# A change to a kernel

A Trainium2 kernel in raw Bass. Each change is traced through the code before it is run; then its result is given, and at the end why.

## The inputs

From the reference program:

~~~python
kernel_name = 'mk_conv_preact_d4_conv_nchw384_r4_a704d7'
~~~

The reference program's inputs, by name, type and shape:

~~~text
x: float32 [16, 96, 16, 16]
L0_conv_qkv_w: float32 [288, 96]
L0_conv_qkv_b: float32 [288]
L0_conv_proj_w: float32 [96, 96]
L0_conv_proj_b: float32 [96]
L0_conv_rpb_table: float32 [225, 12]
L0_conv_rel_index: int32 [64, 64]
L1_conv_w_qkv: float32 [96, 1152]
L1_conv_w_out: float32 [384, 96]
L1_conv_b_out: float32 [96]
L1_conv_pos_emb: float32 [15, 15]
L2_conv_w_dw: float32 [96, 1, 3, 3]
L2_conv_w_pw: float32 [96, 96, 1, 1]
L3_conv_q_w: float32 [96, 96]
L3_conv_q_gamma: float32 [96]
L3_conv_q_beta: float32 [96]
L3_conv_q_mean: float32 [96]
L3_conv_q_var: float32 [96]
L3_conv_k_w: float32 [96, 96]
L3_conv_k_gamma: float32 [96]
L3_conv_k_beta: float32 [96]
L3_conv_k_mean: float32 [96]
L3_conv_k_var: float32 [96]
L3_conv_v_w: float32 [96, 96]
L3_conv_v_gamma: float32 [96]
L3_conv_v_beta: float32 [96]
L3_conv_v_mean: float32 [96]
L3_conv_v_var: float32 [96]
L3_conv_p_w: float32 [96, 96]
L3_conv_p_gamma: float32 [96]
L3_conv_p_beta: float32 [96]
L3_conv_p_mean: float32 [96]
L3_conv_p_var: float32 [96]
~~~

## The kernel

This version passes the check below. Parts that the changes do not touch are left out, as marked.

~~~python
from contextlib import ExitStack
import numpy as np
import concourse.bass as bass
from concourse import mybir
F32 = mybir.dt.float32
BF16 = mybir.dt.bfloat16
I32 = mybir.dt.int32
ALU = mybir.AluOpType
ACT = mybir.ActivationFunctionType
AX = mybir.AxisListType
B, C, SIDE = 16, 96, 16
T = SIDE * SIDE
WIN, WT, NW = 8, 64, 4
HEADS, NP, NU, NH = 12, 3, 2, 2
# ... lines 15 to 24 left out
PAIR_COLS = 2 * WT
CONSTS = {}
_at = 0
for _name, _n in (("ident", 128), ("qmask0", NP), ("kmask0", NH), ("kmask1", NH), ("group_mean", C), ("ones", 128),
                  ("head_blocks", C), ("masks", 2 * WT), ("rows", 2), ("minus_half", 1), ("perm", NW * WT)):
# ... lines 30 to 32 left out
def constants():
    c = np.zeros((128, N_CONST), np.float32)
    p = np.arange(128)
    def put(name, value, rows=128):
        a, b = CONSTS[name]
        c[:rows, a:b] = value
    put("ident", np.eye(128))
    put("qmask0", (p[:, None] % 64 // (NH * HD0) == np.arange(NP)) * np.float32(HD0 ** -0.5))
# ... lines 41 to 43 left out
    put("group_mean", (ch[:, None] // GROUP == ch[None] // GROUP) / np.float32(GROUP * T), C)
# ... lines 45 to 49 left out
    m = np.zeros((2, WT, 2, WT), bool)
    for w in range(NW):
        m[w % 2, :, w // 2] = (ud & (w % 2 == 1)) | (lr & (w // 2 == 1))
    put("masks", m.reshape(128, 2 * WT) * np.float32(NEG))
    perm = np.zeros((WT, NW, WT))
    for w in range(NW):
        src = tok // WIN * WIN + (tok % WIN + w // 2 * 4) % WIN
        perm[WT - 1 - src, w, tok] = 1
    put("perm", perm.reshape(WT, NW * WT), WT)
    put("minus_half", -0.5)
    put("rows", np.stack([p, p + REL_LO], 1))
    return c
class Attention:
    def __init__(self, n, hd):
        self.n, self.hd = n, hd
# ... lines 65 to 74 stand in the diff
        return [i for i, use in enumerate(self.plan) if use[0] == "v"][j if self.wide else 0]
    def rank(self, i):
        return sum((use[0] == "v") == (self.plan[i][0] == "v") for use in self.plan[:i])
class AttentionSems:
    def __init__(self, sem, n):
        self.xn_ready = sem(f"l{n}_xn_ready")
        self.qk_ready = sem(f"l{n}_qk_ready")
        self.v_ready = sem(f"l{n}_v_ready")
        self.evac_a = sem(f"l{n}_evac_a")
        self.evac_b = sem(f"l{n}_evac_b")
        self.scores_ready = sem(f"l{n}_scores_ready")
        self.scores_free = sem(f"l{n}_scores_free")
        self.biased = sem(f"l{n}_biased")
        self.maxed = sem(f"l{n}_maxed")
        self.shifted = sem(f"l{n}_shifted")
        self.inverted = sem(f"l{n}_inverted")
        self.transposed = sem(f"l{n}_transposed")
        self.probsT_sb = sem(f"l{n}_probsT_sb")
        self.pv_done = sem(f"l{n}_pv_done")
        self.divided = sem(f"l{n}_divided")
        self.turned = sem(f"l{n}_turned")
        self.heads_sb = sem(f"l{n}_heads_sb")
        self.out_ready = sem(f"l{n}_out_ready")
        self.y_ready = sem(f"l{n}_y_ready")
        self.residual = sem(f"l{n}_residual")
def build(nc, a, out):
    ctx = ExitStack()
    with ctx:
        ctx.enter_context(nc.allow_non_contiguous_dma(reason="small weights and tables, loaded once"))
        def sb(name, shape, dt=F32):
            return ctx.enter_context(nc.sbuf_tensor(name, shape, dt))
        def sem(name):
# ... lines 107 to 114 stand in the diff
        x = sb("x", [C, B * T])
        cst = sb("cst", [128, N_CONST])
        def const(name, rows=128):
            lo, hi = CONSTS[name]
            return cst[0:rows, lo:hi]
        ident = const("ident")
        ones = const("ones")
        w0_raw = sb("w0_raw", [C, 3, C])
        w0T = sb("w0T", [128, 2 * 128 + C])
        b0_qk = sb("b0_qk", [128, 2])
        b0_q = sb("b0_q", [128, NP])
        b0_k = sb("b0_k", [128, NH])
        b0_v = sb("b0_v", [C, 1])
        p0_raw = sb("p0_raw", [C, C])
        p0T = sb("p0T", [128, C])
# ... lines 130 to 138 left out
        p1 = sb("p1", [128, NP, C])
# ... lines 140 to 172 left out
        xn = [sb(f"xn{i}", [128, T]) for i in range(2)]
        q0 = [sb(f"q0_{i}", [128, NP, T]) for i in range(2)]
        k0 = [sb(f"k0_{i}", [128, NW, NH, WT]) for i in range(2)]
        v0 = [sb(f"v0_{i}", [128, NW, NP * NU, NH * (HD0 + 1)]) for i in range(2)]
        q1 = [sb(f"q1_{i}", [128, NP, T]) for i in range(2)]
        k1 = [sb(f"k1_{i}", [128, NP, NW, NH, WT]) for i in range(2)]
        v1 = [sb(f"v1_{i}", [128, NW, NP * NU, NH * (HD1 + 1)]) for i in range(2)]
        probs = [sb(f"probs{i}", [128, NP * NU, WT]) for i in range(4)]
        row_max = [sb(f"row_max{i}", [128, NP * NU]) for i in range(4)]
        probsT = [sb(f"probsT{i}", [128, NP * 128]) for i in range(4)]
        inv_sum = [sb(f"inv_sum{i}", [128, 2 * HEADS]) for i in range(2)]
        headsN = [sb(f"headsN{i}", [128, INNER]) for i in range(2)]
        heads0 = [sb(f"heads0_{i}", [128, T]) for i in range(2)]
        heads1 = [sb(f"heads1_{i}", [128, NP, T]) for i in range(2)]
        act_first_exp = sb("act_first_exp", [128, 1])
        y_attn = sb("y_attn", [C, T])
        pad = [sb(f"pad{i}", [C, SIDE + 2, 2, SIDE + 2]) for i in range(2)]
        conv = [sb(f"conv{i}", [C, 2 * SIDE, SIDE]) for i in range(2)]
        xn3 = sb("xn3", [C, 2 * T])
        spike_in = sb("spike_in", [128, 2 * T], BF16)
        relu3 = [sb(f"relu3_{i}", [C, 3, 2 * T]) for i in range(2)]
        qkv3 = [sb(f"qkv3_{i}", [C, 3, 2 * T], BF16) for i in range(2)]
        relu_a = sb("relu_a", [C, 2 * T])
        rounded_a = sb("rounded_a", [C, 2 * T])
        rounded = sb("rounded", [C, 2 * T])
# ... lines 198 to 201 left out
        spike_a = sb("spike_a", [128, 2 * T], BF16)
        y3 = sb("y3", [C, 2 * T])
        y_out = [sb(f"y_out{i}", [C, 2 * T]) for i in range(2)]
# ... lines 205 to 216 left out
        gn_step = sem("gn_step")
# ... lines 218 to 220 left out
        L0, L1 = Attention(0, HD0), Attention(1, HD1)
        L0.s, L1.s = AttentionSems(sem, 0), AttentionSems(sem, 1)
        N_X = 4
        def wait(eng, s, v):
            if not (isinstance(v, int) and v <= 0):
                return eng.wait_ge(s, v)
        def x_of(s, n=1):
            return x[:, bass.ds(s * T, n * T)]
# ... lines 229 to 232 left out
        def x_in_of(L, s):
            return (x_turned if L.wide else x)[:, bass.ds(s * T, T)]
# ... lines 235 to 238 left out
        def shifted_pieces(image_like, turned):
            half = WIN // 2
            rolled = turned.rearrange("c (b y x) -> c b y x", b=2, x=WIN)
            pieces = []
            for rows, rows_rolled in ((slice(half, SIDE), slice(0, SIDE - half)), (slice(0, half), slice(SIDE - half, SIDE))):
                lines = image_like.rearrange("c (y x) -> c y x", x=SIDE)[:, rows]
# ... lines 245 to 250 left out
        def _(sp):
# ... lines 252 to 254 left out
            for i in range(N_X):
                sp.dma_start(x[:, i * n * T:(i + 1) * n * T].rearrange("c (b t) -> c b t", t=T),
# ... lines 257 to 266 left out
        def first_loads():
            yield w0_raw[:, :, :], a["L0_conv_qkv_w"].rearrange("(t o) i -> o t i", o=C)
            bias_qk = a["L0_conv_qkv_b"].rearrange("(t p u e) -> u p e t", t=3, p=NP, u=NU)[:, :, :, 0:2]
            for u in range(NU):
                for p in range(NP + 1):
                    at_ = u * 64 + p * NH * HD0
                    yield b0_qk[at_:at_ + NH * HD0, :], bias_qk[u, p % NP]
# ... lines 274 to 276 left out
        def late_loads():
            yield w1[0:C, :], a["L1_conv_w_qkv"]
            yield p1[:, :, :], a["L1_conv_w_out"].rearrange("(p r) c -> r p c", p=NP)
# ... lines 280 to 298 left out
        zero_buffers = [w0T[:, :], p0T[C:, :], *(t[C:, :] for t in xn), *(t[C:, :] for t in heads0),
# ... lines 300 to 316 left out
        def dve_prepare(dve):
# ... lines 318 to 330 left out
            lo = CONSTS["rows"][0]
# ... lines 332 to 339 left out
            step(nc.vector.tensor_tensor(bias1[:, :, :], ps_mix[:, 0:2 * WT].rearrange("p (j k) -> p j k", j=2),
# ... lines 341 to 343 left out
            for u in range(NU):
                step(nc.vector.tensor_copy(
                    w0T[0:C, 0:256].rearrange("c (t u r) -> c u t r", t=2, u=NU)[:, u, :, 0:48].rearrange("c t (p e) -> c t p e", p=NP),
                    bank[0][0:C, 0:2 * C].rearrange("c (t p u e) -> c u t p e", t=2, p=NP, u=NU)[:, u]))
            step(nc.vector.tensor_copy(w0T[0:C, 256:], bank[0][0:C, 2 * C:3 * C]))
            dve.wait_ge(pe_prep, PE_P0)
            step(nc.vector.tensor_copy(p0T[0:C, :], bank[1][0:C, 0:C]))
# ... lines 351 to 354 left out
            def bias_banks(first, end):
                for i in range(first, end):
# ... lines 357 to 359 left out
                    src = bank[2 + i][0:WT, 0:n * 3 * HEADS].rearrange("q (k part g) -> q g k part", k=n, part=3)
# ... lines 361 to 381 left out
            w3 = bank[1][0:C, C:5 * C]
# ... lines 383 to 388 left out
            step(nc.vector.tensor_scalar(q_mean[:, 2:3], bank[0][0:C, 0:1], 1.0 / (C * C), 1e-5, ALU.mult, ALU.max))
# ... lines 390 to 400 left out
            step(nc.vector.tensor_copy(pwT[:, :], bank[0][0:C, C:2 * C]))
# ... lines 402 to 405 left out
        def pe_prepare(pe):
            pe.wait_ge(table_in, TABLE_IN)
            pe.wait_ge(pos_in, 16 * WIN)
            for w in range(NW):
                for yb in range(2):
                    for xb in range(2):
# ... lines 412 to 414 left out
                        last = nc.tensor.matmul(block44(ps_mix[c * WT:(c + 1) * WT, j * WT:(j + 1) * WT], yb, xb),
                                                const("perm", WT)[:, w * WT:(w + 1) * WT],
                                                block44(pos[:, :], yb, xb ^ (w // 2)), start=True, stop=True)
            last.then_inc(pe_prep, 1)
            pe.wait_ge(w_in, W_IN)
            for t in range(3):
                last = nc.tensor.transpose(bank[0][0:C, t * C:(t + 1) * C], w0_raw[:, t, :], ident[0:C, 0:C])
            last.then_inc(pe_prep, 1)
            nc.tensor.transpose(bank[1][0:C, 0:C], p0_raw[:, :], ident[0:C, 0:C]).then_inc(pe_prep, 1)
            pe.wait_ge(dve_prep, done["onehot"])
            for i, k0_ in enumerate(range(0, WT, BIAS_KEYS)):
# ... lines 426 to 428 left out
                for k in range(k0_, min(k0_ + BIAS_KEYS, WT)):
                    for t, n in ((0, REL_LO), (1, REL - REL_LO)):
                        sel = onehot[0:n, t, :].rearrange("r (q k) -> r q k", k=WT)[:, :, k]
                        last = nc.tensor.matmul(bank[2 + i][0:WT, (k - k0_) * 3 * HEADS:(k - k0_ + 1) * 3 * HEADS],
                                                sel, table_parts[0:n, t, :, :], start=(t == 0), stop=(t == 1))
                last.then_inc(pe_prep, 1)
            pe.wait_ge(dve_prep, done["pw_u"])
            nc.tensor.transpose(bank[0][0:C, C:2 * C], pw_u[:, :], ident[0:C, 0:C]).then_inc(pe_prep, 1)
        def pe_late_weights(pe):
            pe.wait_ge(dve_prep, done["pw_abs"])
            for j in range(4):
                last = nc.tensor.transpose(bank[1][0:C, (1 + j) * C:(2 + j) * C], w3_raw[:, j, :], ident[0:C, 0:C])
            last.then_inc(pe_prep, 1)
            nc.tensor.matmul(bank[0][0:C, 0:1], ones[0:C, 0:C], pw_abs[:, :], start=True, stop=True).then_inc(pe_prep, 1)
        STEPS = 8
        SPAN = T // 2
        HB = B // 2
        def gn_count(layer, half):
            return layer * 2 + half + 1
        def dve_stats(dve, layer, s, n=1):
            for j in range(n):
                nc.vector.bn_stats(stats[:, bass.ds((s + j) * 6, 6)], (x_turned if layer == 1 else x)[:, bass.ds((s + j) * T, T)]).then_inc(stat, 1)
        def dve_group_norm(dve, layer, half):
            n = [(gn_count(layer, half) - 1) * STEPS]
            def step(ins):
                n[0] += 1
                ins.then_inc(gn_step, 1)
                dve.wait_ge(gn_step, n[0])
            dve.wait_ge(stat, layer * B + (half + 1) * HB)
# ... lines 458 to 466 left out
            dve.wait_ge(gn_pe, gn_count(layer, half))
            step(nc.vector.tensor_scalar(gn_mean[:, of], ps_mix[0:C, 0:HB], float(SPAN), None, ALU.mult))
            step(nc.vector.tensor_scalar(gn_negmean[:, of], gn_mean[:, of], -1.0, None, ALU.mult))
            step(nc.vector.tensor_tensor(gn_m2[:, :], gn_mean[:, of], gn_mean[:, of], ALU.mult))
            step(nc.vector.tensor_tensor(gn_var[:, :], ps_mix[0:C, HB:2 * HB], gn_m2[:, :], ALU.subtract))
        def pool_group_norm(pool, layer, half):
            n = gn_count(layer, half)
            of = slice(half * HB, (half + 1) * HB)
            pool.wait_ge(gn_step, n * STEPS)
# ... lines 476 to 481 left out
        def gn_ready(eng, layer, half):
            eng.wait_ge(gn_done, 2 * gn_count(layer, half))
        def pe_group_norm(pe, layer, half):
            pe.wait_ge(gn_step, (gn_count(layer, half) - 1) * STEPS + 4)
            nc.tensor.matmul(ps_mix[0:C, 0:2 * HB], const("group_mean", C), gn_in[:, :], start=True, stop=True).then_inc(gn_pe, 1)
        def bank_of(L, parity, i):
            b = (i + parity * len(L.plan)) % 2
            before = sum(L.plan[j][2] for j in range(i) if (j + parity * len(L.plan)) % 2 == b)
            return b, before
        def evacs(L, parity):
            tot = [0, 0]
            for i, use in enumerate(L.plan):
                tot[(i + parity * len(L.plan)) % 2] += use[2]
            return tot
        def evac_before(L, s, parity, b):
            both = evacs(L, 0)[b] + evacs(L, 1)[b]
            if isinstance(s, int):
                return s // 2 * both + (evacs(L, 0)[b] if s % 2 else 0)
            return s.pair * both + (evacs(L, 0)[b] if parity else 0)
        class Sample:
            def __init__(self, pair, parity):
                self.pair, self.parity = pair, parity
            def __add__(self, n):
                return self.pair * 2 + (self.parity + n)
            __radd__ = __add__
            def __mul__(self, n):
                return self.pair * (2 * n) + self.parity * n
            __rmul__ = __mul__
            def shift(self, n):
                return Sample(self.pair + (self.parity + n) // 2, (self.parity + n) % 2)
        def moved(s, n):
            return s + n if isinstance(s, int) else s.shift(n)
        def parity(s):
            return s % 2 if isinstance(s, int) else s.parity
        def win_count(s, w):
            return s * NW + (w + 1)
# ... lines 518 to 521 left out
        def evacuated(eng, L, s, i):
            par = parity(s)
            b, before = bank_of(L, par, i)
            eng.wait_ge(evac_sem(L, par, i), evac_before(L, s, par, b) + before + L.plan[i][2])
        def pe_qkv(pe, L, s, i0, i1):
            par = parity(s)
            if i0 == 0:
                pe.wait_ge(L.s.xn_ready, s + 1)
            for i in range(i0, i1):
                kind, j, _ = L.plan[i]
                b, before = bank_of(L, par, i)
                wait(pe, evac_sem(L, par, i), evac_before(L, s, par, b) + before)
                o = ps_qkv[b]
                if kind != "v":
                    w = w1 if L.wide else w0T
                    for half in {"q": (0,), "k": (1,), "qk": (0, 1)}[kind]:
                        col = half * (INNER if L.wide else 128) + j * 128
                        last = nc.tensor.matmul(o[:, half * T:(half + 1) * T], w[:, col:col + 128], xn[par][:, :],
                                                start=True, stop=True)
                    last.then_inc(L.s.qk_ready, 1)
                    continue
                n = NP * NU * L.hd
                w_v = (w1[:, 2 * INNER:3 * INNER] if L.wide else w0T[:, 256:]).rearrange("i (g h d) -> i h g d", h=NH, d=L.hd)
                windows = range(2 * j, 2 * j + 2) if L.wide else range(NW)
                for at_, w in enumerate(windows):
                    for h in range(NH):
                        last = nc.tensor.matmul(o[h * WT:(h + 1) * WT, at_ * n:(at_ + 1) * n], xn[par][:, w * WT:(w + 1) * WT],
                                                w_v[:, h], start=True, stop=True)
                last.then_inc(L.s.v_ready, 1)
        def pe_scores(pe, L, s, j):
            if j == 0:
                for i in L.qk_indices():
                    evacuated(pe, L, s, i)
            free = wait(pe, L.s.biased, win_count(s, 2 * j - 1))
            if free is not None:
                free.then_inc(L.s.scores_free, 1)
            par = parity(s)
            for p in range(NP):
                for c in range(2):
                    w = 2 * j + c
                    for u in range(NU):
                        rows = slice(u * 64, (u + 1) * 64)
                        q = (q1 if L.wide else q0)[par][rows, p, w * WT:(w + 1) * WT]
                        k = k1[par][rows, p, w, :, :] if L.wide else k0[par][rows, w, :, :]
                        one = nc.tensor.matmul(ps_scores[u][c * WT:(c + 1) * WT, p * 128:(p + 1) * 128], q, k,
                                               start=True, stop=True)
                        if p == NP - 1 and c == 1:
# ... lines 569 to 577 stand in the diff
            par, n = parity(s), NH * (L.hd + 1)
            if L.wide:
                evacuated(pe, L, s, L.v_index(j))
                wait(pe, L.s.divided, pair_count(s, j - 1))
            elif j == 0:
                evacuated(pe, L, s, L.v_index(0))
                wait(pe, L.s.divided, s * 1)
            for g in range(NP * NU):
                p, u = g // NU, g % NU
                for c in range(2):
                    at_ = (0 if L.wide else j * NP * NU * n) + g * n
                    v = (v1 if L.wide else v0)[par][:, 2 * j + c, g, :]
                    last = nc.tensor.matmul(ps_heads[c * WT:(c + 1) * WT, at_:at_ + n],
                                            probsT[2 * j + u][:, p * 128 + c * WT:p * 128 + (c + 1) * WT], v,
                                            start=True, stop=True)
            last.then_inc(L.s.pv_done, 1)
        def head_count(L, s, j):
            return pair_count(s, j) if L.wide else s + 1
        def heads_before(L, s, j, n):
# ... lines 597 to 615 stand in the diff
                    last = nc.tensor.matmul(o, p1[:, p, :], heads1[parity(s)][:, p, :], start=(p == 0), stop=(p == NP - 1))
            else:
                last = nc.tensor.matmul(o, p0T[:, :], image_of_windows(heads0[parity(s)][:, :]), start=True, stop=True)
            last.then_inc(L.s.out_ready, 1)
        def act_norm(act, L, s):
            act.wait_ge(gn_done, 2 * gn_count(L.n, 0))
            if isinstance(s, int) and s < 2 and L.n:
                act.wait_ge(L0.s.v_ready, (B - 1 + s) * L0.v_uses)
            wait(act, L.s.v_ready, s * L.v_uses - L.v_uses)
            src = x_in_of(L, s) if L.wide else windows_of_image(x_in_of(L, s))
            dst = xn[parity(s)][0:C, :]
            nc.scalar.activation(dst if L.wide else dst.rearrange("c (b y x) -> c b y x", b=2, x=WIN), src, ACT.Identity,
                                 bias=gn_shift[:, bass.ds(s * 1, 1)],
                                 scale=gn_rstd[:, bass.ds(s * 1, 1)]).then_inc(L.s.xn_ready, 1)
# ... lines 630 to 643 stand in the diff
            wait(act, L.s.residual, s * 4)
            nc.scalar.activation(y_attn[:, :], ps_mix[0:C, 0:T], ACT.Identity,
                                 bias=(p1_b if L.wide else p0_b)[:, 0:1]).then_inc(L.s.y_ready, 1)
        def evac_q(eng, L, s, i, j, slot):
            par = parity(s)
            b, _ = bank_of(L, par, i)
            if L.wide:
                src, dst = ps_qkv[b][:, 0:T], q1[par][:, j, :]
                if eng == "act":
                    return nc.scalar.activation(dst, src, ACT.Copy, scale=HD1 ** -0.5)
                return nc.vector.tensor_scalar(dst, src, HD1 ** -0.5, None, ALU.mult)
            src, dst = ps_qkv[b][:, 0:T], q0[par][:, slot, :]
            lo = CONSTS["qmask0"][0] + slot
            scale, bias = cst[:, lo:lo + 1], b0_q[:, slot:slot + 1]
            if eng == "act":
                return nc.scalar.activation(dst, src, ACT.Identity, scale=scale, bias=bias)
            return nc.vector.tensor_scalar(dst, src, scale, bias, ALU.mult, ALU.add)
        def evac_k(eng, L, s, i, j, h):
            par = parity(s)
            b, _ = bank_of(L, par, i)
            src = by_window(ps_qkv[b][:, T:2 * T])
# ... lines 665 to 672 left out
            if eng == "act":
                return nc.scalar.activation(dst, src, ACT.Identity, scale=scale, bias=bias)
            return nc.vector.tensor_scalar(dst, src, scale, bias, ALU.mult, ALU.add)
        def evac_v(eng, L, s, i, j, h):
            par = parity(s)
            b, _ = bank_of(L, par, i)
            rows, n = slice(h * WT, (h + 1) * WT), (2 if L.wide else NW) * NP * NU
            src = ps_qkv[b][rows, 0:n * L.hd].rearrange("k (g d) -> k g d", d=L.hd)
            dst = (v1 if L.wide else v0)[par][rows, 2 * j:2 * j + (2 if L.wide else NW), :, h * (L.hd + 1):h * (L.hd + 1) + L.hd]
            dst = dst.rearrange("k w g d -> k (w g) d")
            return nc.scalar.copy(dst, src) if eng == "act" else nc.vector.tensor_copy(dst, src)
        def evacuate(eng, who, L, s, i, first=0, end=99):
            kind, j, _ = L.plan[i]
            if kind == "v":
                todo = [lambda h=h: evac_v(who, L, s, i, j, h) for h in range(NH)]
            else:
                todo = []
                if kind != "k":
                    todo += [lambda h=h: evac_q(who, L, s, i, j, h) for h in range(L.slots)]
                if kind != "q":
                    todo += [lambda h=h: evac_k(who, L, s, i, j, h) for h in range(NH)]
            if first == 0 and kind == "v":
                eng.wait_ge(L.s.v_ready, s * L.v_uses + (L.rank(i) + 1))
                wait(eng, L.s.pv_done, pair_count(s, -3))
            elif first == 0:
                eng.wait_ge(L.s.qk_ready, s * L.qk_uses + (L.rank(i) + 1))
                wait(eng, L.s.scores_ready, s * NW - NW)
            for one in todo[first:end]:
                one().then_inc(evac_sem(L, parity(s), i), 1)
        def dve_bias(dve, L, s, w):
            dve.wait_ge(L.s.scores_ready, win_count(s, w))
            wait(dve, L.s.transposed, win_count(s, w - 4))
            if isinstance(s, int) and s == 0 and L.n:
                dve.wait_ge(L0.s.transposed, win_count(B - 1, w))
            out, scores = probs[w][:, :, :], ps_scores[w % 2][:, 0:NP * NH * WT].rearrange("r (g k) -> r g k", k=WT)
            if L.wide:
                b = bias1[:, w // 2, :].unsqueeze(1).broadcast_to([128, NP * NH, WT])
            else:
                out, scores = (t.rearrange("r (p h) k -> r p (h k)", p=NP) for t in (out, scores))
                b = bias0[:, :, :].rearrange("r (p u h) k -> r u p (h k)", p=NP, u=NU)[:, w % 2]
            nc.vector.tensor_tensor(out, scores, b, ALU.add).then_inc(L.s.biased, 1)
# ... lines 714 to 724 stand in the diff
            groups = HEADS if L.wide else 2 * HEADS
            src = ps_heads[:, 0:groups * (L.hd + 1)].rearrange("q (g d) -> q g d", g=groups)
            dst = head_buffer(L, s, j)[:, 0:groups * L.hd].rearrange("q (g d) -> q g d", g=groups)
            inv = inv_sum[j if L.wide else parity(s)][:, 0:groups]
            nc.vector.reciprocal(inv, src[:, :, L.hd]).then_inc(L.s.inverted, 1)
            dve.wait_ge(L.s.inverted, head_count(L, s, j))
            nc.vector.tensor_tensor(dst, src[:, :, 0:L.hd], inv.unsqueeze(2).broadcast_to([128, groups, L.hd]),
                                    ALU.mult).then_inc(L.s.divided, 1)
        def dve_new_x(dve, L, s):
            dve.wait_ge(L.s.residual, s * 4 + 4)
            dve_stats(dve, L.n + 1, s)
        def by_row(r):
            return r[:, :].unsqueeze(2).broadcast_to([128, NP * NU, WT])
        def pool_shift(pool, L, s, w):
            pool.wait_ge(L.s.maxed, win_count(s, w))
            nc.gpsimd.tensor_tensor(probs[w][:, :, :], probs[w][:, :, :], by_row(row_max[w]),
                                    ALU.subtract).then_inc(L.s.shifted, 1)
        def pool_residual(pool, L, s):
            pool.wait_ge(L.s.y_ready, s + 1)
            pool.wait_ge(gn_done, 2 * gn_count(L.n, 0))
            y = shifted_pieces(x_of(s), y_attn[:, :]) if L.wide else shifted_pieces(y_attn[:, :], x_in_of(L1, s))
            for (straight, turned), (old, new) in zip(y, shifted_pieces(x_of(s), x_in_of(L1, s))):
                if L.wide:
                    nc.gpsimd.tensor_tensor(old, turned, new, ALU.add).then_inc(L.s.residual, 1)
                else:
                    nc.gpsimd.tensor_tensor(new, straight, old, ALU.add).then_inc(L.s.residual, 1)
        def pair_at(s, j):
            return moved(s, j // 2), j % 2
        def pe_sample(pe, L, s, prev, nxt, nxt2):
            pe_scores(pe, L, s, 1)
            if prev:
# ... lines 756 to 769 stand in the diff
            if nxt and L.wide:
                pe_qkv(pe, L, moved(s, 1), L.v_index(1), L.v_index(1) + 1)
            pe_transpose(pe, L, s, 2)
# ... lines 773 to 818 stand in the diff
            for w in (2, 3):
                pool_shift(pool, L, s, w)
            if prev == 2:
                pool_residual(pool, L, moved(s, -2))
            if nxt:
                for w in (0, 1):
                    pool_shift(pool, L, moved(s, 1), w)
        def attention_loop(eng, L, body, half_norm):
            body(eng, L, 0, 0, True, True)
            if half_norm:
                half_norm(eng, L.n, 1)
            body(eng, L, 1, 1, True, True)
            if eng is nc.scalar:
                gn_ready(eng, L.n, 1)
            with eng.Fori(0, B // 2 - 2) as i:
                for par in range(2):
                    body(eng, L, Sample(i + 1, par), 2, True, True)
            if half_norm:
                half_norm(eng, L.n + 1, 0)
            body(eng, L, B - 2, 2, True, False)
# ... lines 839 to 845 stand in the diff
            pe_group_norm(pe, layer, half)
        def pe_last(pe, L):
            pe_out(pe, L, B - 2)
            if L.wide:
                pe_turn(pe, L, B - 1, 0)
            pe_turn(pe, L, B - 1, 1)
            pe_out(pe, L, B - 1)
        def act_last(act, L):
            act_out(act, L, B - 2)
            if L.wide:
                act_heads(act, L, B - 1, 0)
            act_heads(act, L, B - 1, 1)
            act_out(act, L, B - 1)
        def pe_first(pe, L, before):
            if before:
                pe_values(pe, before, B - 1, 1)
            last_qk = L.qk_indices()[-1] + 1
            pe_qkv(pe, L, 0, 0, last_qk)
            if before:
# ... lines 865 to 871 stand in the diff
                evacuate(act, "act", L, 0, i)
# ... lines 873 to 879 stand in the diff
                dve_heads(dve, before, B - 1, 1)
            evacuate(dve, "dve", L, 0, L.v_index(0))
            dve_scores(dve, L, 0, 0)
            if L.wide:
                evacuate(dve, "dve", L, 0, L.v_index(1))
            if before:
                dve_new_x(dve, before, B - 2)
                dve_new_x(dve, before, B - 1)
        def pool_first(pool, L, before):
            if before:
                pool_residual(pool, before, B - 2)
            for w in (0, 1):
                pool_shift(pool, L, 0, w)
            if before:
                pool_residual(pool, before, B - 1)
        PAIRS = B // 2
        N2 = 2 * T
# ... lines 897 to 914 left out
        def act_pad(act, j, par):
            for k in range(2):
                s = j * 2 + k
                act.wait_ge(gn_done, 2 * gn_count(2, 0))
                nc.scalar.activation(pad[par][:, 1:SIDE + 1, k, 1:SIDE + 1], image(x_of(s)), ACT.Identity,
                                     bias=gn_shift[:, bass.ds(s, 1)], scale=gn_rstd[:, bass.ds(s, 1)]).then_inc(l2_norm, 1)
        def tap_of(par, t):
            rows = pad[par][:, :, :, :].rearrange("c y b x -> c (y b) x")
            return rows[:, t // 3 * 2:t // 3 * 2 + 2 * SIDE, t % 3:t % 3 + SIDE]
        DVE_TAPS = 9 - PE_TAPS
        def dve_depthwise(dve, j, par):
            dve.wait_ge(l2_norm, j * 2 + 2)
            wait(dve, l2_pw, j - 1)
# ... lines 928 to 935 left out
        def pe_pointwise(pe, j, par):
            pe.wait_ge(l2_norm, j * 2 + 2)
            wait(pe, l2_y, j - 1)
            o = bank[par][0:C, :].rearrange("c (y x) -> c y x", x=SIDE)
# ... lines 940 to 942 left out
            nc.tensor.matmul(bank[par][0:C, :], pwT[:, :], conv[par][:, :, :].rearrange("c y x -> c (y x)"),
                             start=False, stop=True).then_inc(l2_pw, 1)
        def act_l2_out(act, j, par):
            act.wait_ge(l2_pw, j + 1)
            wait(act, l2_res, j - 1)
            nc.scalar.copy(y_out[par][:, :].rearrange("c (b y x) -> c y b x", b=2, x=SIDE),
                           bank[par][0:C, :].rearrange("c (y b x) -> c y b x", b=2, x=SIDE)).then_inc(l2_y, 1)
        def pool_l2_residual(pool, j, par):
            pool.wait_ge(l2_y, j + 1)
            pool.wait_ge(gn_done, 2 * gn_count(2, 0))
# ... lines 953 to 956 left out
        def act_l2(act, j, par, nxt, nxt2):
            act_l2_out(act, j, par)
            if nxt2:
                act_pad(act, j + 2, par)
        def dve_l2(dve, j, par, nxt, nxt2):
            if nxt:
                dve_depthwise(dve, j + 1, 1 - par)
            if not (isinstance(j, int) and j == 0):
                dve_l2_stats(dve, j - 1)
            if not nxt:
                dve_l2_stats(dve, j)
        def pool_l2(pool, j, par, nxt, nxt2):
            pool_l2_residual(pool, j, par)
        def pe_l2(pe, j, par, nxt, nxt2):
            if nxt:
                pe_pointwise(pe, j + 1, 1 - par)
        l3 = {n: sem("l3_" + n) for n in ("norm", "spike_a0", "spike", "qkv", "relu", "round_a", "round",
                                          "turned", "turned_sb", "kv", "kv_step", "attn", "relu_a", "round_b",
# ... lines 975 to 977 left out
        def act_l3_norm(act, j, par):
            wait(act, l3["spike_a0"], j * 1)
            for k in range(2):
                s = j * 2 + k
                act.wait_ge(gn_done, 2 * gn_count(3, 0))
                nc.scalar.activation(xn3[:, k * T:(k + 1) * T], x_of(s), ACT.Relu, bias=gn_shift[:, bass.ds(s, 1)],
                                     scale=gn_rstd[:, bass.ds(s, 1)]).then_inc(l3["norm"], 1)
        def dve_l3_spike(dve, j, par):
# ... lines 986 to 988 left out
            wait(dve, l3["qkv"], j * 3)
            nc.vector.tensor_scalar(spike_in[0:C, :], rounded[:, :], ROUND, None, ALU.subtract).then_inc(l3["spike"], 1)
        def pe_l3_qkv(pe, j, par):
            pe.wait_ge(l3["spike"], j + 1)
            wait(pe, l3["relu"], j * 3)
            if isinstance(j, int) and j == 0:
                pe.wait_ge(l2_y, PAIRS)
            for i in range(3):
                for part in range(3):
                    last = nc.tensor.matmul(bank[i][0:C, :], w3_parts[:, part, i * C:(i + 1) * C], spike_in[:, :],
                                            start=(part == 0), stop=(part == 2))
                last.then_inc(l3["qkv"], 1)
        def act_l3_relu(act, j, par):
            for i in range(3):
                act.wait_ge(l3["qkv"], j * 3 + (i + 1))
                if i == 0:
                    wait(act, l3["round"], j * 3 - 3)
                nc.scalar.activation(relu3[par][:, i, :], bank[i][0:C, :], ACT.Relu, bias=bn_b[:, i:i + 1],
                                     scale=bn_s4[:, i:i + 1]).then_inc(l3["relu"], 1)
        def dve_l3_round(dve, j, par):
            for i in range(3):
# ... lines 1010 to 1012 left out
                if i == 0:
                    wait(dve, l3["attn"], j - 1)
                nc.vector.tensor_scalar(qkv3[par][:, i, :], relu3[par][:, i, :], ROUND, None, ALU.subtract).then_inc(l3["round"], 1)
        turned = bank[3][:, :].bitcast(BF16)[:, 0:8 * C].rearrange("t (k b c) -> t k b c", k=2, c=C)
        def pe_l3_turn(pe, j, par):
            pe.wait_ge(l3["round"], j * 3 + 3)
            wait(pe, l3["turned_sb"], j)
            for k in range(2):
                for b in range(4):
                    last = nc.tensor.transpose(turned[:, k, b, :], qkv3[par][:, 1 + k, b * 128:(b + 1) * 128], ident_b[:, :])
            last.then_inc(l3["turned"], 1)
        def act_l3_turn(act, j, par):
            act.wait_ge(l3["turned"], j + 1)
            wait(act, l3["kv"], j)
            nc.scalar.copy(kvT[:, :, :, :], turned).then_inc(l3["turned_sb"], 1)
        def pe_l3_kv(pe, j, par):
            pe.wait_ge(l3["turned_sb"], j + 1)
            wait(pe, l3["kv_step"], j * 4)
            for b in range(4):
                last = nc.tensor.matmul(bank[4][0:C, b // 2 * C:(b // 2 + 1) * C], kvT[:, 0, b, :], kvT[:, 1, b, :],
                                        start=(b % 2 == 0), stop=(b % 2 == 1))
            last.then_inc(l3["kv"], 1)
        def dve_l3_kv(dve, j, par):
# ... lines 1036 to 1041 left out
            step(nc.vector.tensor_tensor(kv[:, :, :], bank[4][0:C, 0:2 * C].rearrange("d (b e) -> d b e", b=2),
                                         const("head_blocks", C).unsqueeze(1).broadcast_to([C, 2, C]), ALU.mult))
            wait(dve, l3["attn"], j)
# ... lines 1045 to 1047 left out
        def pe_l3_attn(pe, j, par):
            pe.wait_ge(l3["kv_step"], j * 4 + 4)
            wait(pe, l3["relu_a"], j)
            for b in range(2):
                for part in range(2):
                    last = nc.tensor.matmul(bank[5][0:C, b * T:(b + 1) * T], kv_parts[:, part, b, :],
                                            qkv3[par][:, 0, b * T:(b + 1) * T], start=(part == 0), stop=(part == 1))
            last.then_inc(l3["attn"], 1)
        def act_l3_attn(act, j, par):
            act.wait_ge(l3["attn"], j + 1)
            wait(act, l3["round_b"], j)
            nc.scalar.activation(relu_a[:, :], bank[5][0:C, :], ACT.Relu, scale=ATTN_SCALE).then_inc(l3["relu_a"], 1)
        def dve_l3_attn(dve, j, par):
            dve.wait_ge(l3["relu_a"], j + 1)
            wait(dve, l3["spike_a"], j)
            nc.vector.tensor_scalar(rounded_a[:, :], relu_a[:, :], 4.0, ROUND, ALU.min, ALU.add).then_inc(l3["round_b"], 1)
            dve.wait_ge(l3["round_b"], j + 1)
            wait(dve, l3["proj"], j)
            nc.vector.tensor_scalar(spike_a[0:C, :], rounded_a[:, :], ROUND, None, ALU.subtract).then_inc(l3["spike_a"], 1)
        def pe_l3_proj(pe, j, par):
            pe.wait_ge(l3["spike_a"], j + 1)
            wait(pe, l3["y"], j)
            for part in range(3):
                last = nc.tensor.matmul(bank[6][0:C, :], w3_parts[:, part, 3 * C:4 * C], spike_a[:, :],
                                        start=(part == 0), stop=(part == 2))
            last.then_inc(l3["proj"], 1)
        def act_l3_proj(act, j, par):
            act.wait_ge(l3["proj"], j + 1)
            wait(act, l3["out"], j)
            nc.scalar.activation(y3[:, :], bank[6][0:C, :], ACT.Identity, bias=bn_b[:, 3:4],
                                 scale=bn_s4[:, 3:4]).then_inc(l3["y"], 1)
        def pool_l3_out(pool, j, par):
            pool.wait_ge(l3["y"], j + 1)
            wait(pool, stored[par], j * 8 - par * 8)
            pool.wait_ge(gn_done, 2 * gn_count(3, 0))
            nc.gpsimd.tensor_tensor(y_out[par][:, :], y3[:, :], x_pair(j), ALU.add).then_inc(l3["out"], 1)
        def sp_l3(sp, j, par, nxt, nxt2):
# ... lines 1085 to 1087 left out
        def pe_l3(pe, j, par, nxt, nxt2):
            pe_l3_attn(pe, j, par)
            if nxt:
                pe_l3_turn(pe, j + 1, 1 - par)
                pe_l3_kv(pe, j + 1, 1 - par)
            if nxt2:
                pe_l3_qkv(pe, j + 2, par)
            pe_l3_proj(pe, j, par)
        def act_l3(act, j, par, nxt, nxt2):
            if nxt2:
                act_l3_norm(act, j + 2, par)
            act_l3_attn(act, j, par)
            if nxt:
                act_l3_turn(act, j + 1, 1 - par)
            if nxt2:
                act_l3_relu(act, j + 2, par)
            act_l3_proj(act, j, par)
        def dve_l3(dve, j, par, nxt, nxt2):
            if nxt2:
                dve_l3_spike(dve, j + 2, par)
            dve_l3_attn(dve, j, par)
            if nxt:
                dve_l3_kv(dve, j + 1, 1 - par)
            if nxt2:
                dve_l3_round(dve, j + 2, par)
        def pool_l3(pool, j, par, nxt, nxt2):
            pool_l3_out(pool, j, par)
        @block.vector
        def _(dve):
# ... lines 1117 to 1123 left out
            dve_first(dve, L0, None)
            attention_loop(dve, L0, dve_sample, dve_group_norm)
            dve_first(dve, L1, L0)
            attention_loop(dve, L1, dve_sample, dve_group_norm)
            dve_heads(dve, L1, B - 1, 1)
            dve_depthwise(dve, 0, 0)
            dve_new_x(dve, L1, B - 2)
            dve_new_x(dve, L1, B - 1)
# ... lines 1132 to 1139 left out
        def _(pe):
# ... lines 1141 to 1148 left out
            pe_first(pe, L0, None)
            attention_loop(pe, L0, pe_sample, pe_attention_norm)
            pe_first(pe, L1, L0)
            attention_loop(pe, L1, pe_sample, pe_attention_norm)
            pe_values(pe, L1, B - 1, 1)
            pe_last(pe, L1)
# ... lines 1155 to 1162 left out
        def _(act):
            act.wait_ge(table_in, TABLE_IN)
            nc.scalar.activation(act_first_exp[:, :], cst[:, 0:1], ACT.Exp).then_inc(first_exp, 1)
            act.wait_ge(dve_prep, done["all"])
            act.wait_ge(late_in, LATE_IN)
            act_first(act, L0, None)
            attention_loop(act, L0, act_sample, None)
            act_first(act, L1, L0)
            attention_loop(act, L1, act_sample, None)
            act_last(act, L1)
# ... lines 1173 to 1188 left out
        def _(pool):
# ... lines 1190 to 1199 left out
            pool_first(pool, L0, None)
            attention_loop(pool, L0, pool_sample, pool_group_norm)
            pool_first(pool, L1, L0)
            attention_loop(pool, L1, pool_sample, pool_group_norm)
            for s in (B - 2, B - 1):
                pool_residual(pool, L1, s)
# ... lines 1206 to 1226 left out
~~~

## The check

Each version is built for the chip and then run in the instruction-level simulator with its race detector on. The run must end, and the outputs must be finite and agree with the reference within bounds. A version can fail by a data race, a semaphore race, a deadlock, NaN or inf, wrong values, a read of memory that it has not written, or a refusal by the build. The simulator fills memory that was never written with NaN and refuses most reads of bytes that still belong to an earlier tile.

## Change 1, to the kernel above

~~~diff
--- before.py
+++ after.py
@@ -65,10 +65,9 @@
         self.wide = hd == HD1
         self.slots = 1 if self.wide else NP
         self.plan = [("qk", 0, 3), ("qk", 1, 3), ("v", 0, 2), ("qk", 2, 3), ("v", 1, 2)] if self.wide else \
-            [("q", 0, 3), ("v", 0, 2), ("k", 0, 2)]
+            [("q", 0, 3), ("k", 0, 2), ("v", 0, 2)]
         self.qk_uses = 3 if self.wide else 2
         self.v_uses = 2 if self.wide else 1
-        self.ahead2 = 2 if self.wide else 1
     def qk_indices(self):
         return [i for i, use in enumerate(self.plan) if use[0] != "v"]
     def v_index(self, j):
@@ -107,8 +106,7 @@
             return ctx.enter_context(nc.semaphore(name))
         bank = [ctx.enter_context(nc.psum_tensor(f"bank{i}", [128, 512], F32)) for i in range(8)]
         ps_scores = bank[0:2]
-        ps_probsT = bank[2]
-        ps_headsT = bank[3]
+        ps_probsT = bank[2:4]
         ps_heads = bank[4]
         ps_qkv = bank[5:7]
         ps_mix = bank[7]
@@ -569,9 +567,9 @@
                             one.then_inc(L.s.scores_ready, 1)
         def pe_transpose(pe, L, s, w):
             pe.wait_ge(L.s.shifted, win_count(s, w))
-            wait(pe, L.s.probsT_sb, win_count(s, w - 1))
+            wait(pe, L.s.probsT_sb, win_count(s, w - 2))
             for p in range(NP):
-                last = nc.tensor.transpose(ps_probsT[:, p * 128:(p + 1) * 128], probs[w][:, 2 * p:2 * p + 2, :], ident)
+                last = nc.tensor.transpose(ps_probsT[w % 2][:, p * 128:(p + 1) * 128], probs[w][:, 2 * p:2 * p + 2, :], ident)
             last.then_inc(L.s.transposed, 1)
         def pe_values(pe, L, s, j):
             pe.wait_ge(L.s.probsT_sb, win_count(s, 2 * j + 1))
@@ -597,19 +595,24 @@
             return pair_count(s, j - n) if L.wide else s + (1 - n)
         def head_buffer(L, s, j):
             return headsN[j if L.wide else parity(s)]
+        def pe_mix_normed(pe, L, s, first_late):
+            pe.wait_ge(gn_step, (gn_count(L.n, 1) + (isinstance(s, int) and s >= first_late)) * STEPS)
         def pe_turn(pe, L, s, j):
             pe.wait_ge(L.s.divided, head_count(L, s, j))
             wait(pe, L.s.heads_sb, heads_before(L, s, j, 1))
+            if j == 1:
+                wait(pe, L.s.y_ready, s * 1)
+            pe_mix_normed(pe, L, s, B - 3)
             rows = 128 if L.wide else C
             for p in range(NP if L.wide else 2):
-                last = nc.tensor.transpose(ps_headsT[0:rows, p * 128:(p + 1) * 128],
+                last = nc.tensor.transpose(ps_mix[0:rows, p * 128:(p + 1) * 128],
                                            head_buffer(L, s, j)[:, p * rows:(p + 1) * rows], ident)
             last.then_inc(L.s.turned, 1)
         def pe_out(pe, L, s):
-            pe.wait_ge(L.s.heads_sb, head_count(L, s, 1))
+            turned = moved(s, 1) if L.wide and not (isinstance(s, int) and s >= B - 2) else s
+            pe.wait_ge(L.s.heads_sb, head_count(L, turned, 1 if turned is s else 0))
             wait(pe, L.s.y_ready, s * 1)
-            half_norms = gn_count(L.n, 1) + (isinstance(s, int) and s >= B - 4)
-            pe.wait_ge(gn_step, half_norms * STEPS)
+            pe_mix_normed(pe, L, s, B - 4)
             o = ps_mix[0:C, 0:T]
             if L.wide:
                 for p in range(NP):
@@ -630,14 +633,14 @@
         def act_exp(act, L, s, w):
             act.wait_ge(L.s.transposed, win_count(s, w))
             wait(act, L.s.pv_done, pair_count(s, w // 2 - 2))
-            nc.scalar.activation(probsT[w][:, :], ps_probsT[:, 0:NP * 128], ACT.Exp).then_inc(L.s.probsT_sb, 1)
+            nc.scalar.activation(probsT[w][:, :], ps_probsT[w % 2][:, 0:NP * 128], ACT.Exp).then_inc(L.s.probsT_sb, 1)
         def act_heads(act, L, s, j):
             act.wait_ge(L.s.turned, head_count(L, s, j))
             if L.wide:
                 nc.scalar.copy(heads1[parity(s)][:, :, j * PAIR_COLS:(j + 1) * PAIR_COLS],
-                               ps_headsT[:, 0:NP * PAIR_COLS].rearrange("r (p q) -> r p q", p=NP)).then_inc(L.s.heads_sb, 1)
+                               ps_mix[:, 0:NP * PAIR_COLS].rearrange("r (p q) -> r p q", p=NP)).then_inc(L.s.heads_sb, 1)
             else:
-                nc.scalar.activation(heads0[parity(s)][0:C, :], ps_headsT[0:C, 0:T], ACT.Identity,
+                nc.scalar.activation(heads0[parity(s)][0:C, :], ps_mix[0:C, 0:T], ACT.Identity,
                                      bias=b0_v[:, 0:1]).then_inc(L.s.heads_sb, 1)
         def act_out(act, L, s):
             act.wait_ge(L.s.out_ready, s + 1)
@@ -714,11 +717,13 @@
         def dve_max(dve, L, s, w):
             dve.wait_ge(L.s.biased, win_count(s, w))
             nc.vector.tensor_reduce(row_max[w][:, :], probs[w][:, :, :], AX.X, ALU.max).then_inc(L.s.maxed, 1)
-        def dve_scores(dve, L, s, j):
+        def dve_scores(dve, L, s, j, between=None):
             for u in range(NU):
                 dve_bias(dve, L, s, 2 * j + u)
-            for u in range(NU):
-                dve_max(dve, L, s, 2 * j + u)
+            dve_max(dve, L, s, 2 * j)
+            if between:
+                evacuate(dve, "dve", L, *between)
+            dve_max(dve, L, s, 2 * j + 1)
         def dve_heads(dve, L, s, j):
             dve.wait_ge(L.s.pv_done, pair_count(s, j))
             wait(dve, L.s.turned, heads_before(L, s, j, 2))
@@ -756,14 +761,14 @@
                 pe_values(pe, L, moved(s, -1), 1)
             if nxt:
                 pe_qkv(pe, L, moved(s, 1), L.v_index(0), L.v_index(0) + 1)
+            if prev and L.wide:
+                pe_turn(pe, L, moved(s, -1), 0)
             pe_transpose(pe, L, s, 0)
-            if nxt:
-                pe_qkv(pe, L, moved(s, 1), L.v_index(0) + 1, L.v_index(0) + 2)
+            if nxt and L.wide:
+                pe_qkv(pe, L, moved(s, 1), L.v_index(0) + 1, L.v_index(1))
+            pe_transpose(pe, L, s, 1)
             if prev == 2:
                 pe_out(pe, L, moved(s, -2))
-            pe_transpose(pe, L, s, 1)
-            if prev and L.wide:
-                pe_turn(pe, L, moved(s, -1), 0)
             if nxt:
                 pe_scores(pe, L, moved(s, 1), 0)
             pe_values(pe, L, s, 0)
@@ -773,46 +778,37 @@
             if nxt2:
                 pe_qkv(pe, L, moved(s, 2), 0, 1)
             pe_transpose(pe, L, s, 3)
-            if nxt2 and L.wide:
-                pe_qkv(pe, L, moved(s, 2), 1, 2)
             if prev:
                 pe_turn(pe, L, moved(s, -1), 1)
+            if nxt2:
+                pe_qkv(pe, L, moved(s, 2), 1, 2)
         def act_sample(act, L, s, prev, nxt, nxt2):
-            late = L.v_index(0) + 1
+            if prev and L.wide:
+                act_heads(act, L, moved(s, -1), 0)
             act_exp(act, L, s, 0)
-            if nxt:
-                evacuate(act, "act", L, moved(s, 1), late, 0, 1)
+            if nxt and L.wide:
+                evacuate(act, "act", L, moved(s, 1), L.v_index(0) + 1)
             act_exp(act, L, s, 1)
-            if nxt:
-                evacuate(act, "act", L, moved(s, 1), late, 1)
+            if nxt2:
+                act_norm(act, L, moved(s, 2))
             if prev == 2:
                 act_out(act, L, moved(s, -2))
-            if nxt2:
-                act_norm(act, L, moved(s, 2))
-            if prev and L.wide:
-                act_heads(act, L, moved(s, -1), 0)
             act_exp(act, L, s, 2)
             if nxt2:
-                evacuate(act, "act", L, moved(s, 2), 0, 0, 1)
+                evacuate(act, "act", L, moved(s, 2), 0)
             act_exp(act, L, s, 3)
-            if nxt2:
-                evacuate(act, "act", L, moved(s, 2), 0, 1)
-                if L.wide:
-                    evacuate(act, "act", L, moved(s, 2), 1)
             if prev:
                 act_heads(act, L, moved(s, -1), 1)
+            if nxt2:
+                evacuate(act, "act", L, moved(s, 2), 1)
         def dve_sample(dve, L, s, prev, nxt, nxt2):
-            dve_scores(dve, L, s, 1)
+            dve_scores(dve, L, s, 1, (moved(s, 1), L.v_index(0)) if nxt else None)
             if prev:
                 dve_heads(dve, L, moved(s, -1), 1)
             if nxt:
-                evacuate(dve, "dve", L, moved(s, 1), L.v_index(0))
-            if nxt:
-                dve_scores(dve, L, moved(s, 1), 0)
+                dve_scores(dve, L, moved(s, 1), 0, (moved(s, 1), L.v_index(1)) if L.wide else None)
             if L.wide:
                 dve_heads(dve, L, s, 0)
-                if nxt:
-                    evacuate(dve, "dve", L, moved(s, 1), L.v_index(1))
             if prev == 2:
                 dve_new_x(dve, L, moved(s, -2))
         def pool_sample(pool, L, s, prev, nxt, nxt2):
@@ -839,7 +835,7 @@
             body(eng, L, B - 1, 2, False, False)
         def pe_attention_norm(pe, layer, half):
             if half == 0:
-                pe.wait_ge((L0, L1)[layer - 1].s.y_ready, B - 4)
+                pe.wait_ge((L0, L1)[layer - 1].s.heads_sb, head_count((L0, L1)[layer - 1], B - 4, 1))
             else:
                 if layer:
                     pe.wait_ge(L0.s.y_ready, B)
@@ -865,7 +861,7 @@
                 pe_last(pe, before)
             pe_scores(pe, L, 0, 0)
             pe_qkv(pe, L, 0, last_qk, len(L.plan))
-            pe_qkv(pe, L, 1, 0, L.ahead2)
+            pe_qkv(pe, L, 1, 0, 2)
         def act_first(act, L, before):
             act_norm(act, L, 0)
             for i in L.qk_indices():
@@ -873,7 +869,7 @@
             if before:
                 act_last(act, before)
             act_norm(act, L, 1)
-            for i in range(L.ahead2):
+            for i in range(2):
                 evacuate(act, "act", L, 1, i)
         def dve_first(dve, L, before):
             if before:
~~~

### Trace

1. The diff, hunk by hunk.
 - Narrow `plan` becomes q, k, v; `ahead2` is removed.
 - `ps_probsT` becomes banks 2 and 3; `ps_headsT` is removed.
 - `pe_transpose` uses `ps_probsT[w % 2]` and waits `w - 2`.
 - New `pe_mix_normed`; `pe_turn` writes `ps_mix` (bank 7) and, for j == 1, waits `y_ready`; `pe_out` changes its `heads_sb` wait.
 - `act_exp` and `act_heads` read the new banks.
 - `dve_scores` gains `between`.
 - `pe_sample`, `act_sample` and `dve_sample` are reordered.
 - `pe_attention_norm` waits `heads_sb` instead of `y_ready`.
 - `pe_first` and `act_first` always go two uses ahead.

2. Plan order. With three narrow uses, `bank_of` gives parity 0: q bank 0, k bank 1, v bank 0; parity 1: q 1, k 0, v 1. PE issues v(s+1), q(s+2), k(s+2), which is plan order. Wide issues use 2, then `(v_index(0)+1, v_index(1))` = 3, then 4, then 0 and 1 of s+2, again plan order. The evacuation totals per use (3, 2, 2) follow the entries. The body of `evac_sem` is left out; each matmul still waits `evac_before + before` for its bank. `act_norm(s+2)` waits for the v matmuls through sample s; v is now last in the narrow plan, so q, k and v have all read that xn buffer. No fault here.

3. Two banks for probsT. `wait(pe, L.s.probsT_sb, win_count(s, w - 2))` at w=0, s=1 needs 4+0-1 = 3, the exp of (0,2), which last read bank 2. At w=1 it needs 4, the exp of (0,3), which read bank 3. At s=14, w=3 it needs 58, through (14,1). Each bank is emptied before it is rewritten, and bank 3 no longer has a heads user.

4. Could the moved evacuations deadlock? In DVE body s, `between` evacuates v0(s+1) after the maximum of window 2. PE must first do scores(s,1), values(s-1,1) and qkv v0. Values(s-1,1) needs exp(s-1,3), whose shift and maximum came in body s-1, and in wide also divided(s-1,0), from that body too. Use 4 of s+1 is evacuated inside `dve_scores(s+1,0)`, after biases whose scores PE issues before that qkv. PE values(s,0), standing in front of it, needs divided(s-1,1), which DVE does earlier in body s. On the ScalarE, use 0 of s+2 follows exp 2 as PE's qkv follows transpose 2; use 1 follows heads(s-1,1) as PE's qkv follows its turn. No cycle appears.

5. The normalization waits. For L0 `pe_mix_normed` needs 2*8 = 16, and from s=13 it needs 24. DVE reaches 24 in `half_norm(1, 0)`, before body 14, where turn(13) is issued. The PE matmul for it waits heads_sb 13 (narrow) or 26 (wide), so turn(12,1) has been read; that turn had itself waited y_ready 12, so out(11) has been read. The matmul in bank 7 is therefore ordered on both sides. L1 gives 32, then 40, likewise.

6. Bank 7 in the steady state, narrow. Body s does out(s-2), then turn(s-1,1). Out waits heads_sb s-1, so turn(s-2) has been read. The turn waits y_ready s-1, so out(s-2) has been read. At the tail, out(14), turn(15,1), out(15) wait heads_sb 15, y_ready 15, heads_sb 16. Closed.

7. Bank 7 in the steady state, wide. Body s does turn(s-1,0), out(s-2), turn(s-1,1).
 - turn(s-1,0) waits `heads_before(L, s, j, 1)`, pair_count(s-1,-1) = 2(s-1), that is through turn(s-2,1), the preceding user.
 - out(s-2) takes `turned = moved(s, 1)` and waits pair_count(s-1,0), so turn(s-1,0) has been read.
 - turn(s-1,1) has j == 1 and waits y_ready s-1, so out(s-2) has been read.
 With s=2, s=8 and s=15 this chain holds. The j == 0 turn needs no `y_ready` here because its predecessor is always a turn.

8. Does that still hold at the wide tail? `pe_last` runs `pe_out(pe, L, B - 2)`, then `pe_turn(pe, L, B - 1, 0)`, then the j=1 turn and out(15). Here a j == 0 turn directly follows an out. Its waits, for L1 with s=15:
 - `divided` at pair_count(15,0) = 31: dve_heads(15,0), in DVE body 15, independent of out(14).
 - `heads_sb` at pair_count(15,-1) = 30: act_heads(14,1), done in ScalarE body 15 and already demanded by out(14), which waits head_count(14,1) = 30.
 - `if j == 1:` is false, so there is no `y_ready` wait.
 - `gn_step` at (4+1)*8 = 40: the norm of layer 2 half 0, before body 14; also already demanded by out(14).
 All three waits can be satisfied before act_out(14) runs.

9. The other side: `act_last` starts with `act_out(act, L, B - 2)`, which waits out_ready 15, raised by out(14)'s last matmul, and then reads `ps_mix[0:C, 0:T]`. PE's next instructions are the transposes into `ps_mix[0:128, 0:384]`, covering the same 96 partitions and 256 columns. Could PE queue order help? It orders PE's own writes, not a ScalarE read. Nothing between them waits on y_ready 15; the first such wait is in turn(15,1), after the damage. The Trainium skill's PSUM page states that a TensorE write and a ScalarE read of one bank and quadrant need a semaphore between them, and that the hardware does not arbitrate. The read of y for L1 sample 14 and the overwrite are unordered on every schedule.

10. In `pe_first` for L1, `pe_last(pe, before)` has the narrow L0, which skips the j=0 turn, so the L0 tail remains sound.

11. Weighing. The steady loops, norms and double-buffered probsT close, and no cycle was found, so execution should reach the L1 tail. There bank 7 is rewritten by turn(15,0) while act_out(14) has no ordering against it. Wrong values may follow, but the race detector should report the unordered pair first. The forecast is a data race on `ps_mix`.

Verdict before the run: it fails with a data race (chance of passing: 4 in 100).

### Result

The version failed with a data race.

~~~text
PsumBankConflict: PSUM bank conflict (core 0): Activation READ(bank7) and the earlier PE WRITE(bank7) both use PSUM bank 7, partitions 0-31, and nothing orders them: the earlier instruction is PE instruction #2649 and engine Activation is only synchronized with PE instructions through #2646.
Prior Instruction I-3115 :  PE Matmult out=[dt.float32@bank7_set+256:[[512, 128], [1, 128]]] in=[dt.float32@cst_set:[[842, 128], [1, 128]], dt.float32@headsN0_set+256:[[384, 128], [1, 128]]] start_tensor_calc=True stop_tensor_calc=True is_transpose=True tile_size=(128, 128) tile_position=(0, 0)  update:S[l1_turned]++1
Current Instruction I-4051 : ACT Activation wait:S[l1_residual]>=56 out=[dt.float32@y_attn_set:[[256, 96], [1, 256]]] in=[dt.float32@bank7_set:[[512, 96], [1, 256]], dt.float32@p1_b_set:[[1, 96], [1, 1]], 1, 0] func=ActivationFunctionType.Identity  update:S[l1_y_ready]++1
~~~

## Trying a fix

Steps 8 and 9 found this: the pending write I-3115, updating `l1_turned` from `headsN0`, belongs to turn(15,0); the read I-4051, waiting `l1_residual` >= 56 = 14*4, is act_out(14). Ordering it needs `y_ready` 15 before that turn, only in the wide tail; steady j == 0 turns precede that out.

~~~diff
--- before.py
+++ after.py
@@ -844,4 +844,5 @@
             pe_out(pe, L, B - 2)
             if L.wide:
+                pe.wait_ge(L.s.y_ready, B - 1)
                 pe_turn(pe, L, B - 1, 0)
             pe_turn(pe, L, B - 1, 1)
~~~

The new wait makes all transposes of turn(15,0) follow act_out(14), the fifteenth increment of `y_ready`. That read needs only out(14) and 56 residual increments, from samples through 13, so it does not depend on the held turn and no cycle forms. `act_last` already reads out(14) before heads(15,0). The later turn and out remain chained. Left-out lines after the L1 tail are the main remaining risk; the earlier phases already ran. Chance of passing: 92 in 100.

The patched version passed the check.

The run confirms that `y_ready` 15 before turn(15,0) closes the race, that no deadlock arises, and that the code after the L1 tail passes too; the patched version was not run on a chip. It cures the fault and adds no order beyond the need: turn(15,0) can no longer overlap `act_out` of sample 14, as one bank requires. The `if j == 1:` condition in `pe_turn` could instead be widened for s == B - 1.

## Why change 1 failed

The deciding rule is in the message and in the Trainium skill's PSUM page: two engines on one bank and quadrant need ordering. Before the change the same `pe_last` order was safe, because the turn wrote bank 3 and `pe_out` wrote bank 7.

On a chip the values could come out wrong: the page says overlap raises `PSUM_COLLISION` and mostly corrupts the read, and the turn's first two transposes also overwrite the columns being read. Not run on a chip.

The trace in hindsight. The forecast was right. Steps 8 and 9 decided it: the j == 0 turn directly after an out, without a `y_ready` wait, named the very read and writes that the message reports.

In step 5, "from s=13" is true of `pe_turn` alone: `pe_out` passes `B - 4` to `pe_mix_normed`, so it needs 24 (40 in L1) from s=12; out(12) is issued in body 14 as turn(13) is, so the ordering stands. In step 7, "its predecessor is always a turn" is too wide: the last writer of bank 7 before turn(0,0) and before turn(13,0) is a normalization matmul. The `gn_step` wait in `pe_mix_normed` (32 and 40 in L1) orders those two turns, so neither needs `y_ready`.

The body of `pair_count` is left out, so steps 5, 7 and 8 took its values from use; step 2 rested partly on the unseen `evac_sem`. The first result shows that no deadlock stopped the run before the L1 tail, and the pass of the patched version, which leaves the loops as the change made them, settles the steady-state reorderings for the simulator. No second fault was named.

To carry over. When a change makes two producers share a PSUM bank, check each pair of successive users in the epilogue as well as the loop: a wait left out because the loop order makes it needless can be needed where the tail issues them in another order.
